# A change to a kernel

A Trainium2 kernel in raw Bass. Each change is traced through the code before it is run; then its result is given, and at the end why.

## The kernel

This version passes the check below. Parts that the changes do not touch are left out, as marked.

~~~python
import concourse.bass as bass
from concourse import mybir
from concourse.alu_op_type import AluOpType as ALU
from contextlib import ExitStack
def flamingo(nc, x, ctx_kv, g_xattn, g_ffn, Wq, bq, Wk, bk, Wv, bv, Wo, bo, w_router, w1, w2, w3, out):
    f32, f32r, i32, bf16 = mybir.dt.float32, mybir.dt.float32r, mybir.dt.int32, mybir.dt.bfloat16
    ACT, AX = mybir.ActivationFunctionType, mybir.AxisListType
    B, SQ, EMB = x.shape
    SK = ctx_kv.shape[2]
    HEADS, HD = 16, EMB // 16
    KC = 3
    KW = SK // KC
    P = 128
    DC = EMB // P
    PAIRS = HEADS // 2
    SKP = SK + 1
    QW = 2 * SQ
    KQ = SKP + QW
    LN_EPS = 1e-5
    ONE_ROW = 96
    NSLOT = 3
    NX = 16
    GB = 4
    NG = B // GB
    NE, _, F = w1.shape
    TOK = B * SQ
    TOP = 2
    FC = (F + P - 1) // P
    TILES = TOP * TOK // P + NE - 1
    PER_E = TOK // P
    ROWS = (NE * PER_E + NE) * P
    EARLY, SNAP = 28, 4
    TW = 64
    NS = 3
    NXG, NY = 6, 4
    NI, NIS, GATE = 16, 8, 19
    xn_dram = nc.dram_tensor("xn_scratch", (TOK + P, EMB), f32, kind="Internal").ap()
    table = nc.dram_tensor("slot_table", (ROWS, 2), i32, kind="Internal").ap()
    ctx = ExitStack()
    late = ExitStack()
    with ctx, late:
        def sb(name, shape, dt=f32):
            return ctx.enter_context(nc.sbuf_tensor(name, shape, dt))
        def sem(name):
            return ctx.enter_context(nc.semaphore(name))
# ... lines 46 to 61 left out
        KLO, QHI, KHI, QLO = 0, SKP, KQ, KQ + SKP
        v_sb = sb("v_sb", [KW, NSLOT, KC, HEADS, HD + 1])
        negmax = sb("negmax", [SQ, 2, 2, 4])
        negmax_t = sb("negmax_t", [8, 2, SQ], f32r)
        NP = 14
# ... lines 67 to 69 left out
        lg = sb("lg", [SQ, 2, GB, NE])
# ... lines 71 to 74 left out
        both = sb("both", [SQ, GB, NE], bf16)
# ... lines 76 to 82 left out
        before, ones = sb("before", [SQ, SQ], bf16), sb("ones", [SQ, SQ], bf16)
# ... lines 84 to 87 left out
        n_tiles, n_rest, ct_a, ct_b, n_gap = (sb(n, [1, NE]) for n in ("n_tiles", "n_rest", "ct_a", "ct_b", "n_gap"))
# ... lines 89 to 91 left out
        e_idx, s_idx, w_idx = (sb(n, [1, TW], i32) for n in ("e_idx", "s_idx", "w_idx"))
# ... lines 93 to 99 left out
        split = late.enter_context(nc.sbuf_tensor("split", [P, 2, DC, 2 * KQ], f32r))
        stack = late.enter_context(nc.sbuf_tensor("stack", [ONE_ROW + 1, NSLOT, PAIRS, KQ], f32r))
        ctx_l, ctx_h = (late.enter_context(nc.sbuf_tensor(n, [P, NSLOT, DC, SKP], f32r)) for n in ("ctx_l", "ctx_h"))
        ctx_raw = late.enter_context(nc.sbuf_tensor("ctx_raw", [P, DC, SK], f32))
        probs = late.enter_context(nc.sbuf_tensor("probs", [KW, NP, 4 * SQ], f32))
        late.close()
        w3_lo, w3_hi = sb("w3_lo", [P, NE, F]), sb("w3_hi", [P, NE, F])
        w2_sb = sb("w2_sb", [P, FC, NE, EMB])
# ... lines 108 to 112 left out
        ps = ctx.enter_context(nc.psum_tensor("ps", [P, 8, 512], f32))
        WARM = 56
        MAXB, EXPB, PVB, BA, BB_, BC = 0, 2, 4, 5, 6, 7
        XTB, AB, BB, HTB, YB = 0, 1, 2, 3, 4
# ... lines 117 to 119 left out
        s_w2h, s_w2l, s_htl = sem("s_w2h"), sem("s_w2l"), sem("s_htl")
# ... lines 121 to 136 left out
        s_max_ps, s_max, s_nm_ps, s_nm_t = (sem(n) for n in ("s_max_ps", "s_max", "s_nm_ps", "s_nm_t"))
# ... lines 138 to 142 left out
        s_xn2, s_xn2_ps, s_xn2_t, s_lg_ps, s_lg = (sem(n) for n in ("s_xn2", "s_xn2_ps", "s_xn2_t", "s_lg_ps", "s_lg"))
        s_xn2st = [sem(f"s_xn2st{n}") for n in range(GB)]
        s_wr_ps, s_wr_t = sem("s_wr_ps"), sem("s_wr_t")
        s_shift, s_rexp, s_both, s_cum, s_rank = (sem(n) for n in ("s_shift", "s_rexp", "s_both", "s_cum", "s_rank"))
# ... lines 147 to 150 left out
        s_tot, s_map = sem("s_tot"), sem("s_map")
        s_w13, s_w2 = sem("s_w13"), sem("s_w2")
# ... lines 153 to 157 left out
        FIRST, LAST = -3, B
        MAX_IN = (0, 1, 2, 3, 5, 7, 9, 10)
        MAP_AT = [(GB * SNAP + n, k) for n, k in ((8, 2), (8, 5), (9, 1), (9, 2), (9, 5), (11, 2), (11, 5), (12, 2), (12, 5), (13, 1), (13, 2), (13, 5))]
        SPLIT, PARTS = 4, 13
        SPARE = 32 * DC + 16 * (B - GB * (SNAP + 1))
        LG, RK, CT = 384, 400, 440
        UNITS = [list(range(n, n + GB)) for n in range(0, B, GB)]
        NU = len(UNITS)
        def routed_in(i):
            if i == B - 1:
                return NU - 2
            return (i - 6) // GB if i >= 6 and (i - 6) % GB == 0 and (i - 6) // GB < NU - 2 else None
        def settled_in(i):
            return (i - 7) // GB if i >= 7 and (i - 7) % GB == 0 and (i - 7) // GB < NU - 2 else None
        def placed_before(u):
            return TOP * sum(len(UNITS[n]) for n in range(u % 2, u, 2))
        def placed(n, g):
            return 16 * TOP * sum(len(UNITS[u]) for u in range(g, n, 2))
        def wait(eng, s, v):
            if v > 0:
                eng.wait_ge(s, v)
        def place_of(n):
            return (n - B) % NSLOT
        def max_banks(c, t):
            if c == 0 and t % 2:
                return EXPB, EXPB + 1
            return (BB_, BC) if c == B - 1 and t in (3, 5) else (MAXB, MAXB + 1)
        def stacked(n):
            return 256 * (n // NSLOT + 1) - (96 if n % NSLOT == 0 else 0)
        def live(n):
            return n if 0 <= n < B else None
        def raw_of(b):
            return ctx_raw[:, :, :] if b >= NSLOT else staged[1][:, DC * SK * b:DC * SK * b + DC * SK].rearrange("p (c s) -> p c s", c=DC)
        def w2_parts(e):
            n = F - P * (FC - 1)
            return [tuple(w[:, 0:FC - 1, e, :] for w in (w2_sb, w2_h, w2_l)), tuple(w[0:n, FC - 1, e, :] for w in (w2_sb, w2_h, w2_l))]
        def xrow(n):
            return xa[:, n % NX, :]
        def bc_e(ap):
            return ap.rearrange("p (b o) -> p b o", o=1).broadcast_to([SQ, GB, NE])
        def bc_b(ap):
            return ap.rearrange("p (o e) -> p o e", o=1).broadcast_to([SQ, GB, NE])
        block = ctx.enter_context(nc.Block())
        @block.sync
        def _(sp):
            def load_ctx(b):
                if b > NSLOT:
                    sp.wait_ge(s_clo, b)
                sp.dma_start(raw_of(b), ctx_kv[b, :, :].rearrange("(c p) s -> p c s", p=P)).then_inc(s_ctx[b % NSLOT], 16)
            def load_x(g):
                if g >= 4:
                    wait(sp, s_xn2, GB * (g - 3))
                    for n in range(GB):
                        wait(sp, s_x2st[n], 16 * (g - 3))
                sp.dma_start(xa[:, GB * g % NX:GB * g % NX + GB, :], x[GB * g:GB * g + GB, :, :].rearrange("b q d -> q b d")).then_inc(s_x[g % 4], 16)
# ... lines 213 to 215 left out
            sp.dma_start(wk_raw, Wk.rearrange("(k p) n -> p k n", p=P)).then_inc(s_wk, 16)
            sp.dma_start(bq_sb[:, :], bq.rearrange("(k p) -> p k", p=P), allow_slow_non_contiguous=True).then_inc(s_wq, 16)
            sp.dma_start(bk_sb[:, :], bk.rearrange("(k p) -> p k", p=P), allow_slow_non_contiguous=True).then_inc(s_wk, 16)
            sp.dma_start(wv_raw, Wv.rearrange("(k p) n -> p k n", p=P)).then_inc(s_wv, 16)
            load_ctx(1)
            load_ctx(2)
            def store_x2(b):
                wait(sp, s_st2, b + 1)
                sp.dma_start(out[SQ * b:SQ * b + SQ, :], xrow(b)).then_inc(s_x2st[b % GB], 16)
            def store_xn2(r):
                if r == GB * (SNAP + 1):
                    sp.wait_ge(s_spare, SPARE)
                sp.wait_ge(s_xn2 if r < B - 1 else s_xn2_end, min(r + 1, B - 1) if r < B - 1 else 1)
                sp.dma_start(xn_dram[SQ * r:SQ * r + SQ, :], xn2[:, r % GB, :]).then_inc(s_xn2st[r % GB], 16)
            def load_idx(t):
                at = sp.value_load(s_idx[0:1, t:t + 1], min_val=0, max_val=ROWS // P - 1)
                wait(sp, s_idx_in[t % NIS], 16 * (t // NIS))
                sp.dma_start(idx[:, t % NI, :], table.rearrange("(t p) c -> t p c", p=P)[bass.ds(at, 1), :, :].rearrange("t p c -> p (t c)")
                             ).then_inc(s_idx_in[t % NIS], 16)
            for i in range(FIRST, LAST + 1):
                s, a = live(i + 2), live(i + 3)
                if i == LAST - 2:
                    sp.wait_ge(s_map, 1)
                    for g in range(2):
                        sp.wait_ge(s_scat[g], placed(SNAP + 1, g))
                    sp.sem_inc(s_met_sp, 1)
                if a is not None and NSLOT - 1 <= a < B - 1:
# ... lines 243 to 248 left out
                    def from_high(g):
                        rows, pr = slice(32 * g, 32 * g + 32), slice(DC * g, DC * g + DC)
                        sp.dma_start(dst[0:32, pr, 0:SKP], src[rows, :, KHI:KHI + SKP]).then_inc(s_stack[s % NSLOT], 16)
                        sp.dma_start(dst[0:32, pr, SKP:KQ], src[rows, :, QHI:QHI + QW]).then_inc(s_stack[s % NSLOT], 16)
                    def from_low(g):
                        rows, pr = slice(32 * g, 32 * g + 32), slice(DC * g, DC * g + DC)
                        sp.dma_start(dst[32:64, pr, :], src[rows, :, KLO:KLO + KQ]).then_inc(s_stack[s % NSLOT], 16)
                        sp.dma_start(dst[64:96, pr, :], src[rows, :, KHI:KHI + KQ]).then_inc(s_stack[s % NSLOT], 16)
# ... lines 257 to 289 left out
                for n in (2 * i - 6, 2 * i - 5) if 3 <= i < 8 else (i + 2,) if 8 <= i < 14 else ():
                    sp.dma_start(w1_sb[:, n // NE, n % NE, :], w1[n % NE, P * (n // NE):P * (n // NE) + P, :]).then_inc(s_w13, 16)
                if i >= 7 and i % GB == 3 and (i + 9) // GB < NG:
                    load_x((i + 9) // GB)
                if i == LAST - 2:
                    sp.wait_ge(s_stack[(B - 1) % NSLOT], stacked(B - 1))
                    sp.wait_ge(s_w13, 16 * DC * NE)
                    for e in range(NE):
                        sp.dma_start(w3_lo[:, e, :], w3[e, 0:P, :]).then_inc(s_w13, 16)
                    sp.wait_ge(s_exp_ps, 12 * (B - 2) + 6)
                    sp.wait_ge(s_nmrow[0][(B - 1) % NSLOT], 32 * ((B - 1) // NSLOT + 1))
                    for e in range(NE):
                        if e == 3:
                            sp.wait_ge(s_exp_ps, 12 * (B - 1))
                        sp.dma_start(w3_hi[:, e, :], w3[e, P:2 * P, :]).then_inc(s_w13, 16)
                    for t in range(4):
                        load_idx(t)
                if i == LAST - 1:
                    sp.wait_ge(s_nmrow[1][(B - 1) % NSLOT], 32 * ((B - 1) // NSLOT + 1))
                    for c in range(FC):
                        n = min(P, F - P * c)
                        sp.dma_start(w2_sb[0:n, c, :, :], w2[:, P * c:P * c + n, :].rearrange("e p d -> p e d")).then_inc(s_w2, 16)
                    for t in range(4, NI):
                        load_idx(t)
            store_xn2(B - 2)
            store_x2(B - 1)
            store_xn2(B - 1)
            for t in range(TILES):
                sp.wait_ge(s_add[t % NIS], 16 * (t // NIS + 1))
                sp.sem_inc(s_done, 1)
                if t + NI < EARLY:
                    load_idx(t + NI)
                if t == GATE:
                    sp.wait_ge(s_map, 2)
                    for g in range(2):
# ... lines 325 to 331 left out
        def _(gp):
# ... lines 333 to 352 left out
            gp.wait_ge(s_msk, 1)
            def nm_rows(c, half):
                wait(gp, s_nm_t, 2 * c + half + 1)
                wait(gp, s_exp_ps, 12 * (c - NSLOT + 1))
                gp.sem_inc(s_met_gp, 1)
                dst = stack[ONE_ROW:ONE_ROW + 1, place_of(c), 4 * half:4 * half + 4, :].bitcast(f32)
                for h in range(2):
                    gp.dma_start(dst[:, :, SKP + SQ * h:SKP + SQ * h + SQ],
                                 negmax_t[4 * h:4 * h + 4, half, :].bitcast(f32)).then_inc(s_nmrow[half][c % NSLOT], 16)
            def stack_first():
                src, dst = split[:, 0, :, :].bitcast(f32), stack[:, place_of(0), :, :].bitcast(f32)
# ... lines 364 to 374 left out
            def place(u, j, k):
                gp.wait_ge(s_slots, u + 1)
                gp.sem_inc(s_met_gp, 1)
                gp.indirect_dma_start(table, bass.IndirectOffsetOnAxis(ap=slots_i[:, u % 2, GB * k + j:GB * k + j + 1], axis=0),
                                      pay[:, UNITS[u][j], k, :], None).then_inc(s_scat[u % 2], 16)
            def ctx_low(a):
                gp.wait_ge(s_chi, a + 1)
                gp.wait_ge(s_clo, a)
                gp.tensor_tensor(ctx_l[:, a % NSLOT, :, 0:SK], raw_of(a),
                                 ctx_h[:, a % NSLOT, :, 0:SK].bitcast(f32), ALU.subtract).then_inc(s_clo, 1)
            def queries(a):
                gp.wait_ge(s_q_raw, a + 1)
# ... lines 387 to 457 left out
            def stored(n_batches):
                for n in range(GB):
                    gp.wait_ge(s_xn2st[n], 16 * (n_batches // GB))
                    gp.wait_ge(s_x2st[n], 16 * (n_batches // GB))
                gp.sem_inc(s_met_gp, 1)
            def gather(t):
                gp.wait_ge(s_idx_in[t % NIS], 16 * (t // NIS + 1))
                wait(gp, s_xg_ps, t - NXG + 1)
                gp.sem_inc(s_met_gp, 1)
                gp.indirect_dma_start(xg[:, t % NXG, :], None, xn_dram, bass.IndirectOffsetOnAxis(ap=idx[:, t % NI, 0:1], axis=0)
                                      ).then_inc(s_xg[t % NXG], 16)
            def add(t):
                if t > 0:
                    done = gp.value_load(w_idx[0:1, t:t + 1], min_val=1, max_val=TILES)
                    gp.wait_ge(s_done, done)
                gp.wait_ge(s_y, t + 1)
                gp.sem_inc(s_met_gp, 1)
                gp.indirect_dma_start(out, bass.IndirectOffsetOnAxis(ap=idx[:, t % NI, 0:1], axis=0), y[:, t % NY, :], None,
                                      compute_op=ALU.add).then_inc(s_add[t % NIS], 16)
            AHEAD = 4
# ... lines 478 to 492 left out
        def _(act):
            def load_x(g):
                act.dma_start(xa[:, GB * g:GB * g + GB, :], x[GB * g:GB * g + GB, :, :].rearrange("b q d -> q b d")).then_inc(s_x[g], 16)
            def load_out_weights(g):
                for m in range(2):
                    act.dma_start(wo_sb[64 * g + 32 * m:64 * g + 32 * m + 32, :, :],
                                  Wo.rearrange("(m k g r) n -> m g r k n", m=2, k=2, g=2)[m, g, :, :, :]).then_inc(s_wo, 16)
                    act.dma_start(bv_col[64 * g + 32 * m:64 * g + 32 * m + 32, :],
                                  bv.rearrange("(m k g r) -> m g r k", m=2, k=2, g=2)[m, g, :, :], allow_slow_non_contiguous=True).then_inc(s_bv, 16)
            act.dma_start(gates_in[:, 0:1], g_xattn.rearrange("(a b) -> a b", a=1).broadcast_to([SQ, 1])).then_inc(s_gate, 16)
            act.dma_start(gates_in[:, 1:2], g_ffn.rearrange("(a b) -> a b", a=1).broadcast_to([SQ, 1])).then_inc(s_gate, 16)
# ... lines 504 to 506 left out
            def root1(g):
                act.wait_ge(s_half1, g + 1)
                act.activation(lnv1[:, :], half1[:, :], ACT.Ln, scale=-2.0).then_inc(s_ln1, 1)
                act.wait_ge(s_ln1, g + 1)
                act.activation(lnr1[:, :], lnv1[:, :], ACT.Exp, scale=-0.5).then_inc(s_rs1, 1)
            def turned(t):
                act.wait_ge(s_xg_ps, t + 1)
                wait(act, s_b, t - NS + 1)
                act.activation(xg_t[:, t % NS, :, :], ps[:, XTB, 0:DC * P], ACT.Copy).then_inc(s_xg_t, 1)
            def root2(r):
                act.wait_ge(s_half2, r + 1)
                act.activation(lnv2[:, :], half2[:, :], ACT.Ln, scale=-2.0).then_inc(s_ln2, 1)
                act.wait_ge(s_ln2, r + 1)
                act.activation(lnr2[:, :], lnv2[:, :], ACT.Exp, scale=-0.5).then_inc(s_rs2, 1)
            def route_exp(u):
                act.wait_ge(s_shift, u + 1)
                act.activation(r_exp[:, :], r_exp[:, :], ACT.Exp).then_inc(s_rexp, 1)
            def value_out(s, ch, bank):
                act.wait_ge(s_v_ps, KC * s + ch + 1)
                if ch == 0:
                    wait(act, s_pv, 4 * (s - NSLOT + 1))
                act.activation(v_sb[:, s % NSLOT, ch, :, 0:HD], ps[0:KW, bank, 0:EMB].rearrange("p (h d) -> p h d", d=HD), ACT.Copy).then_inc(s_v, 1)
            def ctx_high(a):
                act.wait_ge(s_ctx[a % NSLOT], 16 * (a // NSLOT + 1))
                wait(act, s_v_ps, KC * (a - NSLOT + 1))
                act.activation(ctx_h[:, a % NSLOT, :, 0:SK], raw_of(a), ACT.Copy).then_inc(s_chi, 1)
            act.wait_ge(s_x[0], 16)
            load_out_weights(0)
# ... lines 535 to 539 left out
            def step(i):
# ... lines 541 to 543 left out
                for k in range(12):
# ... lines 545 to 550 left out
                    if k == 10 and r is not None:
                        act.wait_ge(s_xn2_ps, r + 1)
                        wait(act, s_lg_ps, r - GB + 1)
                        act.activation(xn2_t[:, r % GB, :, :], ps[:, BC, 0:DC * SQ], ACT.Copy).then_inc(s_xn2_t, 1)
                    if b is not None:
# ... lines 556 to 572 left out
                    if k == 3 and a is not None:
                        act.wait_ge(s_xn_ps, a + 1)
                        wait(act, s_q_ps, a)
                        act.activation(xn_t[:, :, :], ps[:, BB_, P:P + DC * SQ], ACT.Copy).then_inc(s_xn_t, 1)
                    if k in ((7, 9) if i == FIRST else (4, 9)) and a is not None:
                        m = k // 9
                        act.wait_ge(s_k_ps, DC * a + m + 1)
                        if a >= 2:
                            act.wait_ge(s_stack[(a - 2) % NSLOT], stacked(a - 2))
                        act.activation(split[:, a % 2, m, KHI:KHI + SK], ps[:, BB_ if m else BC, 0:SK], ACT.Identity, bias=bk_sb[:, m:m + 1]).then_inc(s_khi, 1)
                    if k == 6 and a is not None:
                        act.wait_ge(s_q_ps, a + 1)
# ... lines 585 to 607 left out
                    if k == 10 and i == B - 1:
                        turned(0)
            def negmax_out(c, half, bank):
                act.wait_ge(s_nm_ps, 2 * c + half + 1)
                if c > 0:
                    act.wait_ge(s_nmrow[half][(c - 1) % NSLOT], 32 * ((c - 1) // NSLOT + 1))
                act.activation(negmax_t[:, half, :], ps[0:8, bank, 0:SQ], ACT.Copy).then_inc(s_nm_t, 1)
            def third_batch():
                value_out(0, 2, BC)
                act.wait_ge(s_xn_ps, 3)
                act.activation(xn_t[:, :, :], ps[:, BB_, P:P + DC * SQ], ACT.Copy).then_inc(s_xn_t, 1)
                act.wait_ge(s_q_ps, 3)
                act.wait_ge(s_qhi, 2)
# ... lines 621 to 625 left out
                for m in range(DC):
                    act.wait_ge(s_k_ps, 2 * DC + m + 1)
                    act.activation(split[:, 0, m, KHI:KHI + SK], ps[:, BB_ if m else BC, 0:SK], ACT.Identity, bias=bk_sb[:, m:m + 1]).then_inc(s_khi, 1)
            for i in range(FIRST, LAST):
                step(i)
# ... lines 631 to 634 left out
            def attention_out(e):
                act.wait_ge(s_pv, 4 * e + 4)
                act.wait_ge(s_ot_ps, e)
                act.activation(pv_t[:, :, :], ps[:, PVB, 0:4 * SQ], ACT.Copy).then_inc(s_pv_t, 1)
            def out_turned(e):
                act.wait_ge(s_on_ps, e + 1)
                act.wait_ge(s_o_ps, e)
                act.activation(o_t[:, :, :], ps[:, BA, 0:DC * SQ], ACT.Copy).then_inc(s_o_t, 1)
            def norm_turned(r):
                act.wait_ge(s_xn2_ps, r + 1)
                act.wait_ge(s_lg_ps, r - GB + 1)
                act.activation(xn2_t[:, r % GB, :, :], ps[:, BC, 0:DC * SQ], ACT.Copy).then_inc(s_xn2_t, 1)
            root2(B - 2)
            route_exp(NU - 2)
            for t in range(TILES + 1):
# ... lines 650 to 655 left out
                if t > 0:
                    act.wait_ge(s_h_ps, t)
                    wait(act, s_y_ps, t - 1)
                    if t - 1 < PARTS:
                        act.activation(h_t[:, :, :], ps[:, HTB, 0:FC * P], ACT.Copy).then_inc(s_h_t, 1)
                    else:
                        act.activation(ht_h[:, :, :], ps[:, HTB, 0:FC * P].rearrange("p (c q) -> p c q", c=FC), ACT.Copy).then_inc(s_h_t, 1)
                if 0 <= t - SPLIT < NE:
                    if t == SPLIT:
                        act.wait_ge(s_pv, 4 * B)
                        act.wait_ge(s_w2, 16 * FC)
                    for raw, high, low in w2_parts(t - SPLIT):
                        act.activation(high, raw, ACT.Copy).then_inc(s_w2h, 1)
# ... lines 669 to 674 left out
                if t == 1:
                    out_turned(B - 1)
                if t == 2:
                    act.preload_act_table_set("natural_log_exp_and_others")
                    root2(B - 1)
                if t == 4:
                    act.preload_act_table_set("natural_log_exp_and_others")
                    route_exp(NU - 1)
        @block.vector
        def _(dve):
            chain = [0]
            def link(ins):
                chain[0] += 1
                ins.then_inc(s_link, 1)
                dve.wait_ge(s_link, chain[0])
            def ctx_low(a):
                dve.wait_ge(s_chi, a + 1)
                dve.tensor_tensor(ctx_l[:, a, :, 0:SK], raw_of(a), ctx_h[:, a, :, 0:SK].bitcast(f32),
                                  ALU.subtract).then_inc(s_clo, 1)
            def weight_low(raw, low, high, n):
                dve.wait_ge(s_whi, n)
                dve.tensor_tensor(low[:, :, :], raw, high[:, :, :].bitcast(f32), ALU.subtract).then_inc(s_wlo, 1)
            def rows_of(g, rows):
                dve.wait_ge(s_x[g % 4], 16 * (g // 4 + 1))
                for n in rows:
                    last = dve.bn_stats(st1[:, n, :], xrow(GB * g + n))
                link(last)
                for n in rows:
                    last = dve.bn_aggr(mv1[:, g % 2, n, :], st1[:, n, :])
                if GB - 1 in rows:
                    link(last)
                    halve1(g)
            def halve1(g):
                dve.tensor_scalar(half1[:, :], mv1[:, g % 2, :, 1], LN_EPS, -0.5, ALU.add, ALU.mult).then_inc(s_half1, 1)
            def polish1(g):
                dve.wait_ge(s_rs1, g + 1)
                link(dve.tensor_tensor(lnt1[:, :], lnr1[:, :], lnr1[:, :], ALU.mult))
                link(dve.tensor_tensor(lnt1[:, :], lnt1[:, :], half1[:, :], ALU.mult))
                dve.scalar_tensor_tensor(out=rstd1[:, g % 2, :], in0=lnt1[:, :], scalar=1.5, in1=lnr1[:, :], op0=ALU.add,
                                         op1=ALU.mult).then_inc(s_rstd1, 1)
                dve.wait_ge(s_rstd1, g + 1)
            def polish2(r):
                dve.wait_ge(s_rs2, r + 1)
                link(dve.tensor_tensor(lnt2[:, :], lnr2[:, :], lnr2[:, :], ALU.mult))
                link(dve.tensor_tensor(lnt2[:, :], lnt2[:, :], half2[:, :], ALU.mult))
                dve.scalar_tensor_tensor(out=rstd2[:, r % 2:r % 2 + 1], in0=lnt2[:, :], scalar=1.5, in1=lnr2[:, :], op0=ALU.add,
                                         op1=ALU.mult).then_inc(s_rstd2, 1)
# ... lines 722 to 728 left out
                def over_e(ap):
                    return ap.rearrange("p (b o) -> p b o", o=1).broadcast_to([SQ, n, NE])
                def over_b(ap):
                    return ap.rearrange("p (o e) -> p o e", o=1).broadcast_to([SQ, n, NE])
# ... lines 733 to 798 left out
            def step(i):
# ... lines 800 to 803 left out
                for k in range(12):
# ... lines 805 to 825 left out
                        dve.wait_ge(s_rsum, e + 1)
                        wait(dve, s_on_ps, e)
                        dve.tensor_tensor(o_nat[:, :].rearrange("p (h d) -> p h d", d=HD), heads[:, :, 0:HD],
                                          rsum[:, :].rearrange("p (h o) -> p h o", o=1).broadcast_to([SQ, HEADS, HD]), ALU.mult).then_inc(s_o_nat, 1)
                    if k == 10 and e is not None:
                        dve.wait_ge(s_o_ps, e + 1)
                        dve.wait_ge(s_xb, e + 1)
                        dve.scalar_tensor_tensor(out=xrow(e), in0=ps[0:SQ, BA, 0:EMB], scalar=tanh_g[:, 0:1], in1=xrow(e),
                                                 op0=ALU.mult, op1=ALU.add).then_inc(s_x2, 1)
                    if k in (5, 10) and a is not None:
                        m = k // 10
                        dve.wait_ge(s_khi, DC * a + m + 1)
                        dve.scalar_tensor_tensor(out=split[:, a % 2, m, KLO:KLO + SK], in0=ps[:, BB_ if m else BC, 0:SK], scalar=bk_sb[:, m:m + 1],
                                                 in1=split[:, a % 2, m, KHI:KHI + SK].bitcast(f32), op0=ALU.add,
                                                 op1=ALU.subtract).then_inc(s_klo, 1)
                    if k in MAX_IN and c is not None:
                        t = MAX_IN.index(k)
                        half, p4 = t // 4, t % 4
                        dve.wait_ge(s_max_ps, 8 * c + t + 1)
                        if p4 == 0:
                            wait(dve, s_nm_ps, 2 * c + half - 1)
                        m1, m2 = max_banks(c, t)
                        dve.tensor_reduce(negmax[:, half, :, p4], ps[0:SQ, m1:m2 + 1, 0:SK], axis=AX.X, op=ALU.max, negate=True).then_inc(s_max, 1)
                    if k == 10 and e is not None:
                        dve.wait_ge(s_x2, e + 1)
                        dve.bn_stats(st2[:, :], xrow(e)).then_inc(s_st2, 1)
                    if k == 5 and i == -1:
                        dve.wait_ge(s_tanh, 1)
                        dve.wait_ge(s_bo, 16)
                        link(dve.tensor_scalar(bo_gated[:, :], bo_sb, tanh_g[:, 0:1], None, ALU.mult))
                        dve.wait_ge(s_bv, 64)
                        for n in range(DC):
                            last = dve.tensor_scalar(o_t[:, n, :], head_rows[:, 0:1].broadcast_to([P, SQ]), 0.0, bv_col[:, n:n + 1], ALU.mult, ALU.add)
                        last.then_inc(s_bvb, 1)
                    if k == 9 and i == -1:
                        dve.wait_ge(s_bo_ps, 1)
                        dve.scalar_tensor_tensor(out=bo_gated[:, :], in0=ps[0:SQ, BA, 0:EMB], scalar=tanh_g[:, 0:1], in1=bo_gated[:, :],
                                                 op0=ALU.mult, op1=ALU.add).then_inc(s_bog, 1)
                    if k == 1 and r is not None:
                        polish2(r)
                    if k == 5 and i % GB == 0 and 1 <= i // GB + 1 < NG:
                        polish1(i // GB + 1)
                    if i == -2 and k == 8:
                        rows_of(1, (0, 1))
                    if i == -1 and k == 11:
                        rows_of(1, (2, 3))
                    if i >= 0 and i % GB == 1 and (i + 7) // GB < NG and k == 1:
                        rows_of((i + 7) // GB, (0, 1))
                    if i >= 0 and i % GB == 3 and (i + 5) // GB < NG and k in (1, 2):
                        rows_of((i + 5) // GB, (k + 1,))
                    if k == 11 and e is not None:
                        dve.wait_ge(s_st2, e + 1)
                        wait(dve, s_xn2, e - 1)
                        link(dve.bn_aggr(mv2[:, e % 2, :], st2[:, :]))
                        dve.tensor_scalar(half2[:, :], mv2[:, e % 2, 1:2], LN_EPS, -0.5, ALU.add, ALU.mult).then_inc(s_half2, 1)
                    if k == 11 and i == GB * SNAP + 7:
                        dve.wait_ge(s_tot, 1)
                        link(dve.tensor_copy(n_rest[:, :], ps[0:1, BB_, CT:CT + NE]))
                    if (i, k) in MAP_AT:
                        early_map(MAP_AT.index((i, k)))
                    if k == 11 and r is not None:
                        dve.wait_ge(s_lg_ps, r + 1)
                        dve.tensor_copy(lg[:, r // GB % 2, r % GB, :], ps[0:SQ, BB_, LG:LG + NE]).then_inc(s_lg, 1)
                    if routed is not None and k == (2 if i == B - 1 else 1):
                        dve.wait_ge(s_lg, GB * routed + GB)
                        route(routed, 0)
                    if routed is not None and k == (5 if i == B - 1 else 2):
                        route(routed, 1)
                    if routed is not None and k == 5:
                        route(routed, 6)
                    if i == B - 1 and k == 8:
                        route(routed, 2)
                    if routed is not None and k == 11:
                        route(routed, 3)
                    if settled is not None and k == 1:
                        route(settled, 2)
                    if settled is not None and k == 5:
                        route(settled, 4)
# ... lines 904 to 906 left out
                if i == -2:
                    for m in range(DC):
                        dve.wait_ge(s_khi, 2 * DC + m + 1)
                        dve.scalar_tensor_tensor(out=split[:, 0, m, KLO:KLO + SK], in0=ps[:, BB_ if m else BC, 0:SK], scalar=bk_sb[:, m:m + 1],
                                                 in1=split[:, 0, m, KHI:KHI + SK].bitcast(f32), op0=ALU.add, op1=ALU.subtract).then_inc(s_klo, 1)
                if i == 2:
                    dve.wait_ge(s_iota, 1)
# ... lines 914 to 919 left out
            def counted(of, limits):
                counts = of.rearrange("p (e o) -> p e o", o=1).broadcast_to([1, NE, PER_E])
                link(dve.tensor_tensor(n_cmp[:, :, :], counts, limits[:, :].rearrange("p (o n) -> p o n", o=1).broadcast_to([1, NE, PER_E]), ALU.is_gt))
            def partial(src, part):
                old, new = (ct_a, ct_b) if part % 2 else (ct_b, ct_a)
                if part == 0:
                    link(dve.tensor_copy(ct_a[:, :], src[:, :]))
                else:
                    d = 1 << part - 1
                    dve.tensor_copy(new[:, 0:d], old[:, 0:d])
                    link(dve.tensor_tensor(new[:, d:NE], old[:, d:NE], old[:, 0:NE - d], ALU.add))
            def summed(src):
                for part in range(4):
                    partial(src, part)
                return ct_b
            def over_t(ap, n):
                return ap.rearrange("p (o e) -> p o e", o=1).broadcast_to([1, n, NE])
            def compared(ends, n, at):
                link(dve.tensor_tensor(e_cmp[:, 0:n, :], over_t(ends, n), at[:, 0:n].rearrange("p (t o) -> p t o", o=1).broadcast_to([1, n, NE]), ALU.is_le))
            def scaled(out, factors, n):
                link(dve.tensor_tensor(out[:, 0:n, :], e_cmp[:, 0:n, :], over_t(factors, n), ALU.mult))
            def added(out, parts, n):
                link(dve.tensor_reduce(out[:, 0:n], parts[:, 0:n, :], axis=AX.X, op=ALU.add))
            def early_map(part):
                n = EARLY
                if part == 0:
                    counted(n_rest[:, :], floors)
                    link(dve.tensor_reduce(n_tiles[:, :], n_cmp[:, :, :], axis=AX.X, op=ALU.add))
                if part in (1, 2):
                    partial(n_tiles, 2 * part - 2)
                    partial(n_tiles, 2 * part - 1)
                if part == 3:
                    link(dve.tensor_scalar(taken_c[:, :], ct_b[:, :], float(EARLY), None, ALU.min))
                    dve.memset(taken[:, NE:NE + 1], 0.0)
                if part == 4:
                    dve.tensor_copy(taken[:, 0:1], taken_c[:, 0:1])
                    link(dve.tensor_tensor(taken[:, 1:NE], taken_c[:, 1:NE], taken_c[:, 0:NE - 1], ALU.subtract))
                    link(dve.tensor_scalar(n_gap[:, :], taken[:, 0:NE], -1.0, float(PER_E), ALU.mult, ALU.add))
                if part == 5:
                    compared(taken_c[:, :], n, tile_no)
                if part == 6:
                    added(e_tile, e_cmp, n)
                    dve.tensor_copy(e_idx[:, 0:n], e_tile[:, 0:n])
                if part == 7:
                    scaled(e_mul, n_gap[:, :], n)
                if part == 8:
                    added(s_tile, e_mul, n)
                if part == 9:
                    scaled(e_mul, taken[:, 0:NE], n)
                    link(dve.tensor_tensor(s_tile[:, 0:n], s_tile[:, 0:n], tile_no[:, 0:n], ALU.add))
                if part == 10:
                    added(w_tile, e_mul, n)
                    dve.tensor_copy(s_idx[:, 0:n], s_tile[:, 0:n])
                if part == 11:
                    link(dve.tensor_scalar(w_tile[:, 0:n], w_tile[:, 0:n], 1.0, None, ALU.max))
                    dve.tensor_copy(w_idx[:, 0:n], w_tile[:, 0:n]).then_inc(s_map, 1)
            def late_map(part):
                rest = TILES - EARLY
                if part == 0:
                    dve.wait_ge(s_tot, 2)
                    counted(ps[0:1, BC, 0:NE], thresh)
                    link(dve.tensor_reduce(n_tiles[:, :], n_cmp[:, :, :], axis=AX.X, op=ALU.add))
# ... lines 982 to 993 left out
                if part == 2:
# ... lines 995 to 1003 left out
                    dve.tensor_copy(s_idx[:, EARLY:TILES], s_tile[:, 0:rest])
                    dve.tensor_copy(w_idx[:, EARLY:TILES], w_tile[:, 0:rest]).then_inc(s_map, 1)
            def heads_out(e):
                dve.wait_ge(s_ot_ps, e + 1)
                heads = ps[0:SQ, BA, :].rearrange("p (h c) -> p h c", c=32)
                dve.reciprocal(rsum[:, :], heads[:, :, HD]).then_inc(s_rsum, 1)
                dve.wait_ge(s_rsum, e + 1)
                dve.wait_ge(s_on_ps, e)
                dve.tensor_tensor(o_nat[:, :].rearrange("p (h d) -> p h d", d=HD), heads[:, :, 0:HD],
                                  rsum[:, :].rearrange("p (h o) -> p h o", o=1).broadcast_to([SQ, HEADS, HD]), ALU.mult).then_inc(s_o_nat, 1)
            def residual(e):
                dve.wait_ge(s_o_ps, e + 1)
                dve.wait_ge(s_xb, e + 1)
                dve.scalar_tensor_tensor(out=xrow(e), in0=ps[0:SQ, BA, 0:EMB], scalar=tanh_g[:, 0:1], in1=xrow(e),
                                         op0=ALU.mult, op1=ALU.add).then_inc(s_x2, 1)
                dve.wait_ge(s_x2, e + 1)
                dve.bn_stats(st2[:, :], xrow(e)).then_inc(s_st2, 1)
                dve.wait_ge(s_st2, e + 1)
                dve.wait_ge(s_xn2, e - 1)
                link(dve.bn_aggr(mv2[:, e % 2, :], st2[:, :]))
                dve.tensor_scalar(half2[:, :], mv2[:, e % 2, 1:2], LN_EPS, -0.5, ALU.add, ALU.mult).then_inc(s_half2, 1)
            def last_norm(r):
                polish2(r)
                dve.wait_ge(s_rstd2, r + 1)
                dve.wait_ge(s_xn2_ps, r - GB + 1)
                dve.wait_ge(s_xn2st[r % GB], 16 * (r // GB))
                dve.tensor_scalar(xn2[:, r % GB, :], xrow(r), mv2[:, r % 2, 0:1], rstd2[:, r % 2:r % 2 + 1], ALU.subtract, ALU.mult).then_inc(s_xn2_end, 1)
            def take_logits(r):
                dve.wait_ge(s_lg_ps, r + 1)
                dve.tensor_copy(lg[:, r // GB % 2, r % GB, :], ps[0:SQ, BB_, LG:LG + NE]).then_inc(s_lg, 1)
            for i in range(FIRST, LAST):
                step(i)
            polish2(B - 2)
            for t in range(TILES + 1):
                if t == 2:
                    residual(B - 1)
                if t - 1 >= PARTS:
                    dve.wait_ge(s_h_t, t)
                    dve.tensor_tensor(ht_l[:, :, :], ps[:, HTB, 0:FC * P].rearrange("p (c q) -> p c q", c=FC), ht_h[:, :, :].bitcast(f32),
                                      ALU.subtract).then_inc(s_htl, 1)
                if t < TILES:
                    dve.wait_ge(s_silu, t + 1)
# ... lines 1046 to 1055 left out
                if t == 3:
                    take_logits(B - 1)
                    dve.wait_ge(s_lg, B)
                    route(NU - 1, 0)
                if t > 0:
# ... lines 1061 to 1083 left out
        def _(pe):
# ... lines 1085 to 1087 left out
            def exps(b, k):
# ... lines 1089 to 1091 left out
                if k == 0 and b == 0:
                    pe.wait_ge(s_max, 8)
                if k % 6 == 0:
                    pe.wait_ge(s_nmrow[k // 6][b % NSLOT], 32 * (b // NSLOT + 1))
# ... lines 1096 to 1131 left out
            def value_proj(s, ch, bank):
                for j, (c, w) in enumerate(((ctx_h, wv_h), (ctx_l, wv_h), (ctx_h, wv_l))):
                    for n in range(DC):
                        last = pe.matmul(ps[0:KW, bank, 0:EMB], c[:, s % NSLOT, n, KW * ch:KW * ch + KW], w[:, n, :],
                                         start=(j + n == 0), stop=(j + n == DC + 1))
                last.then_inc(s_v_ps, 1)
            def key_proj(a, m, bank):
                for j, (w, c) in enumerate(((wk_h, ctx_h), (wk_l, ctx_h), (wk_h, ctx_l))):
                    for n in range(DC):
                        last = pe.matmul(ps[:, bank, 0:SKP], w[:, n, P * m:P * m + P], c[:, a % NSLOT, n, :],
                                         start=(j + n == 0), stop=(j + n == DC + 1))
                last.then_inc(s_k_ps, 1)
            def negmax_turn(c, half, bank):
                pe.wait_ge(s_max, 8 * c + 4 * half + 4)
                pe.transpose(ps[0:8, bank, 0:SQ], negmax[:, half, :, :].rearrange("p a b -> p (a b)"), ident[0:SQ, 0:SQ]).then_inc(s_nm_ps, 1)
            def turn2(r, bank):
                for m in range(DC):
                    last = pe.transpose(ps[:, bank, SQ * m:SQ * m + SQ], xn2[:, r % GB, P * m:P * m + P], ident[0:SQ, 0:SQ])
                last.then_inc(s_xn2_ps, 1)
            def logits(r, bank, col):
                pe.wait_ge(s_xn2_t, r + 1)
                for m in range(DC):
                    last = pe.matmul(ps[0:SQ, bank, col:col + NE], xn2_t[:, r % GB, m, :], wr_t[:, m, :], start=(m == 0), stop=(m == DC - 1))
                last.then_inc(s_lg_ps, 1)
            def ranks(u, bank):
                n = len(UNITS[u])
# ... lines 1158 to 1171 left out
            def step(i):
# ... lines 1173 to 1176 left out
                for k in range(12):
                    if k == 1 and (a is not None or b is not None):
                        if i >= 3:
                            pe.wait_ge(s_lg, i - 2)
                            if settled_in(i) is not None:
                                pe.wait_ge(s_slot, settled_in(i) + 1)
# ... lines 1183 to 1281 left out
                    if k == 9 and r is not None:
# ... lines 1283 to 1289 left out
                        if i == B - 2:
                            pe.wait_ge(s_max, 8 * (B - 1) + 6)
                        turn2(r, BC)
                    if k == 9 and e is not None:
# ... lines 1294 to 1299 left out
                    if k == 10 and i == B - 1:
                        pe.wait_ge(s_max, 8 * B)
                        turn_rows(0)
                    if k == 11 and s is not None:
# ... lines 1304 to 1308 left out
                    if k == 11 and r is not None:
# ... lines 1310 to 1313 left out
                        else:
                            pe.wait_ge(s_lg, i - 2)
                        if routed is not None:
                            ranks(routed, BB_)
                        logits(r, BB_, LG)
                        if i == GB * SNAP + 7:
                            pe.wait_ge(s_cum, SNAP + 1)
                            pe.matmul(ps[0:1, BB_, CT:CT + NE], ones[:, 0:1], cum[:, SNAP % 2, :], start=True, stop=True).then_inc(s_tot, 1)
            def turn_rows(t):
                pe.wait_ge(s_xg[t % NXG], 16 * (t // NXG + 1))
                wait(pe, s_xg_t, t)
                for k in range(DC):
                    last = pe.transpose(ps[:, XTB, P * k:P * k + P], xg[:, t % NXG, P * k:P * k + P], ident[:, :])
                last.then_inc(s_xg_ps, 1)
# ... lines 1328 to 1350 left out
            def attention_out(e):
                pe.wait_ge(s_x2, e)
                pe.wait_ge(s_pv_t, e + 1)
                for g in range(4):
                    last = pe.transpose(ps[0:SQ, BA, P * g:P * g + P], pv_t[:, g, :], ident[:, :])
                last.then_inc(s_ot_ps, 1)
            def out_turned(e):
                pe.wait_ge(s_o_nat, e + 1)
                for m in range(DC):
                    last = pe.transpose(ps[:, BA, SQ * m:SQ * m + SQ], o_nat[:, P * m:P * m + P], ident[0:SQ, 0:SQ])
                last.then_inc(s_on_ps, 1)
            def out_proj(e):
                pe.wait_ge(s_o_t, e + 1)
                for n in range(DC):
                    last = pe.matmul(ps[0:SQ, BA, 0:EMB], o_t[:, n, :], wo_sb[:, n, :], start=(n == 0), stop=(n == DC - 1))
                last.then_inc(s_o_ps, 1)
            def total():
                pe.wait_ge(s_cum, NU)
                pe.matmul(ps[0:1, BC, 0:NE], ones[:, 0:1], cum[:, (NU - 1) % 2, :], start=True, stop=True).then_inc(s_tot, 1)
            pe.wait_ge(s_map, 1)
            pe.wait_ge(s_hpad, 1)
            def inner(t, w, bank, e, s):
                for k in range(DC):
                    last = pe.matmul(ps[:, bank, 0:F], xg_t[:, t % NS, k, :], w[k][:, bass.ds(e, 1), :].rearrange("p e f -> p (e f)"),
                                     start=(k == 0), stop=(k == DC - 1))
                last.then_inc(s, 1)
            e_m = None
            for t in range(TILES + 1):
                o, m, x1 = t - 1, t, t + 1
                e_o = e_m
                if m < TILES:
                    e_m = pe.value_load(e_idx[0:1, m:m + 1], min_val=0, max_val=NE - 1)
                    if m == 0:
                        pe.wait_ge(s_w13, 16 * DC * NE)
                    pe.wait_ge(s_xg_t, m + 1)
                    wait(pe, s_silu, m)
                    inner(m, (w1_sb[:, 0], w1_sb[:, 1]), AB, e_m, s_a)
                if o >= 0:
                    pe.wait_ge(s_h, o + 1)
                    wait(pe, s_h_t, o)
                    wait(pe, s_htl, o - PARTS)
                    for c in range(FC):
                        last = pe.transpose(ps[:, HTB, P * c:P * c + P], h[:, P * c:P * c + P], ident[:, :])
                    last.then_inc(s_h_ps, 1)
                if t == 2:
                    out_proj(B - 1)
                if t == 3:
                    pe.wait_ge(s_xn2_t, B - 1)
                    pe.wait_ge(s_xn2_end, 1)
                    turn2(B - 1, BC)
                if t == 5:
                    pe.wait_ge(s_x2, B)
                    ranks(NU - 1, BA)
# ... lines 1404 to 1420 left out
                if t == 1:
                    out_turned(B - 1)
                    pe.wait_ge(s_slot, NU - 1)
                    pe.wait_ge(s_lg, B - 2)
                    logits(B - 2, BB_, LG)
                if t == 3:
                    pe.wait_ge(s_lg, B - 1)
                    logits(B - 1, BB_, LG)
                if o >= 0:
                    if o == 0:
                        pe.wait_ge(s_w2, 16 * FC)
                        pe.wait_ge(s_pv_t, B)
                    pe.wait_ge(s_h_t, o + 1)
                    wait(pe, s_y, o)
                    if o == PARTS:
                        pe.wait_ge(s_w2l, 2 * NE)
                    wait(pe, s_htl, o - PARTS + 1)
                    terms = ((h_t, w2_sb),) if o < PARTS else ((ht_h, w2_h), (ht_h, w2_l), (ht_l, w2_h))
                    for j, (ht, w) in enumerate(terms):
                        for c in range(FC):
                            n = min(P, F - P * c)
                            last = pe.matmul(ps[:, YB, 0:EMB], ht[0:n, c, :], w[0:n, c, bass.ds(e_o, 1), :].rearrange("p e d -> p (e d)"),
                                             start=(j + c == 0), stop=(j == len(terms) - 1 and c == FC - 1))
                    last.then_inc(s_y_ps, 1)
_INS = ['x', 'ctx_1024', 'g_xattn', 'g_ffn', 'L0_xattn_Wq', 'L0_xattn_bq', 'L0_xattn_Wk', 'L0_xattn_bk', 'L0_xattn_Wv',
        'L0_xattn_bv', 'L0_xattn_Wo', 'L0_xattn_bo', 'L0_ffn_w_router', 'L0_ffn_w1', 'L0_ffn_w2', 'L0_ffn_w3']
def kernel(**inputs):
    import numpy as np
    import concourse.bacc as bacc
    from concourse.bass_utils import run_bass_kernel_spmd
    nc = bacc.Bacc("TRN2", target_bir_lowering=False, num_devices=1)
    arrays, args = {}, []
    for name in _INS:
        a = inputs[name]
        if name == 'ctx_1024':
# ... lines 1456 to 1458 left out
        args.append(nc.dram_tensor(f"in_{name}_dram", a.shape, mybir.dt.from_np(a.dtype), kind="ExternalInput").ap())
    b, q, d = inputs['x'].shape
    args.append(nc.dram_tensor("out_0_dram", (b * q + 128, d), mybir.dt.float32, kind="ExternalOutput").ap())
# ... lines 1462 to 1465 left out
~~~

## The check

Each version is built for the chip and then run in the instruction-level simulator with its race detector on. The run must end, and the outputs must be finite and agree with the reference within bounds. A version can fail by a data race, a semaphore race, a deadlock, NaN or inf, wrong values, a read of memory that it has not written, or a refusal by the build. The simulator fills memory that was never written with NaN and refuses most reads of bytes that still belong to an earlier tile.

## Change 1, to the kernel above

~~~diff
--- before.py
+++ after.py
@@ -302,11 +302,12 @@
                         if e == 3:
                             sp.wait_ge(s_exp_ps, 12 * (B - 1))
                         sp.dma_start(w3_hi[:, e, :], w3[e, P:2 * P, :]).then_inc(s_w13, 16)
+                    sp.dma_start(w2_sb[:, 0, :, :], w2[:, 0:P, :].rearrange("e p d -> p e d")).then_inc(s_w2, 16)
                     for t in range(4):
                         load_idx(t)
                 if i == LAST - 1:
                     sp.wait_ge(s_nmrow[1][(B - 1) % NSLOT], 32 * ((B - 1) // NSLOT + 1))
-                    for c in range(FC):
+                    for c in range(1, FC):
                         n = min(P, F - P * c)
                         sp.dma_start(w2_sb[0:n, c, :, :], w2[:, P * c:P * c + n, :].rearrange("e p d -> p e d")).then_inc(s_w2, 16)
                     for t in range(4, NI):
@@ -687,6 +688,13 @@
                 chain[0] += 1
                 ins.then_inc(s_link, 1)
                 dve.wait_ge(s_link, chain[0])
+            def maximum(c, t):
+                half, p4 = t // 4, t % 4
+                dve.wait_ge(s_max_ps, 8 * c + t + 1)
+                if p4 == 0:
+                    wait(dve, s_nm_ps, 2 * c + half - 1)
+                m1, m2 = max_banks(c, t)
+                dve.tensor_reduce(negmax[:, half, :, p4], ps[0:SQ, m1:m2 + 1, 0:SK], axis=AX.X, op=ALU.max, negate=True).then_inc(s_max, 1)
             def ctx_low(a):
                 dve.wait_ge(s_chi, a + 1)
                 dve.tensor_tensor(ctx_l[:, a, :, 0:SK], raw_of(a), ctx_h[:, a, :, 0:SK].bitcast(f32),
@@ -838,14 +846,8 @@
                         dve.scalar_tensor_tensor(out=split[:, a % 2, m, KLO:KLO + SK], in0=ps[:, BB_ if m else BC, 0:SK], scalar=bk_sb[:, m:m + 1],
                                                  in1=split[:, a % 2, m, KHI:KHI + SK].bitcast(f32), op0=ALU.add,
                                                  op1=ALU.subtract).then_inc(s_klo, 1)
-                    if k in MAX_IN and c is not None:
-                        t = MAX_IN.index(k)
-                        half, p4 = t // 4, t % 4
-                        dve.wait_ge(s_max_ps, 8 * c + t + 1)
-                        if p4 == 0:
-                            wait(dve, s_nm_ps, 2 * c + half - 1)
-                        m1, m2 = max_banks(c, t)
-                        dve.tensor_reduce(negmax[:, half, :, p4], ps[0:SQ, m1:m2 + 1, 0:SK], axis=AX.X, op=ALU.max, negate=True).then_inc(s_max, 1)
+                    if k in MAX_IN and c is not None and (k > 0 or c == 0):
+                        maximum(c, MAX_IN.index(k))
                     if k == 10 and e is not None:
                         dve.wait_ge(s_x2, e + 1)
                         dve.bn_stats(st2[:, :], xrow(e)).then_inc(s_st2, 1)
@@ -873,19 +875,21 @@
                         rows_of((i + 7) // GB, (0, 1))
                     if i >= 0 and i % GB == 3 and (i + 5) // GB < NG and k in (1, 2):
                         rows_of((i + 5) // GB, (k + 1,))
+                    if k == 11 and i == GB * SNAP + 7:
+                        dve.wait_ge(s_tot, 1)
+                        link(dve.tensor_copy(n_rest[:, :], ps[0:1, BB_, CT:CT + NE]))
+                    if k == 11 and r is not None:
+                        dve.wait_ge(s_lg_ps, r + 1)
+                        dve.tensor_copy(lg[:, r // GB % 2, r % GB, :], ps[0:SQ, BB_, LG:LG + NE]).then_inc(s_lg, 1)
+                    if k == 11 and i >= -1 and live(i + 2) is not None:
+                        maximum(i + 2, 0)
                     if k == 11 and e is not None:
                         dve.wait_ge(s_st2, e + 1)
                         wait(dve, s_xn2, e - 1)
                         link(dve.bn_aggr(mv2[:, e % 2, :], st2[:, :]))
                         dve.tensor_scalar(half2[:, :], mv2[:, e % 2, 1:2], LN_EPS, -0.5, ALU.add, ALU.mult).then_inc(s_half2, 1)
-                    if k == 11 and i == GB * SNAP + 7:
-                        dve.wait_ge(s_tot, 1)
-                        link(dve.tensor_copy(n_rest[:, :], ps[0:1, BB_, CT:CT + NE]))
                     if (i, k) in MAP_AT:
                         early_map(MAP_AT.index((i, k)))
-                    if k == 11 and r is not None:
-                        dve.wait_ge(s_lg_ps, r + 1)
-                        dve.tensor_copy(lg[:, r // GB % 2, r % GB, :], ps[0:SQ, BB_, LG:LG + NE]).then_inc(s_lg, 1)
                     if routed is not None and k == (2 if i == B - 1 else 1):
                         dve.wait_ge(s_lg, GB * routed + GB)
                         route(routed, 0)
@@ -1374,17 +1378,19 @@
                     last = pe.matmul(ps[:, bank, 0:F], xg_t[:, t % NS, k, :], w[k][:, bass.ds(e, 1), :].rearrange("p e f -> p (e f)"),
                                      start=(k == 0), stop=(k == DC - 1))
                 last.then_inc(s, 1)
-            e_m = None
+            e_m, e_next = None, pe.value_load(e_idx[0:1, 0:1], min_val=0, max_val=NE - 1)
             for t in range(TILES + 1):
                 o, m, x1 = t - 1, t, t + 1
                 e_o = e_m
                 if m < TILES:
-                    e_m = pe.value_load(e_idx[0:1, m:m + 1], min_val=0, max_val=NE - 1)
+                    e_m = e_next
                     if m == 0:
                         pe.wait_ge(s_w13, 16 * DC * NE)
                     pe.wait_ge(s_xg_t, m + 1)
                     wait(pe, s_silu, m)
                     inner(m, (w1_sb[:, 0], w1_sb[:, 1]), AB, e_m, s_a)
+                    if x1 < TILES:
+                        e_next = pe.value_load(e_idx[0:1, x1:x1 + 1], min_val=0, max_val=NE - 1)
                 if o >= 0:
                     pe.wait_ge(s_h, o + 1)
                     wait(pe, s_h_t, o)
@@ -1434,9 +1440,10 @@
                     wait(pe, s_y, o)
                     if o == PARTS:
                         pe.wait_ge(s_w2l, 2 * NE)
-                    wait(pe, s_htl, o - PARTS + 1)
                     terms = ((h_t, w2_sb),) if o < PARTS else ((ht_h, w2_h), (ht_h, w2_l), (ht_l, w2_h))
                     for j, (ht, w) in enumerate(terms):
+                        if j == 2:
+                            pe.wait_ge(s_htl, o - PARTS + 1)
                         for c in range(FC):
                             n = min(P, F - P * c)
                             last = pe.matmul(ps[:, YB, 0:EMB], ht[0:n, c, :], w[0:n, c, bass.ds(e_o, 1), :].rearrange("p e d -> p (e d)"),
~~~

### Trace

1. Hunks in order.
- SP, `i == LAST - 2`: the load of `w2_sb[:, 0, :, :]` is issued here, +16 on `s_w2`. At `LAST - 1` the loop becomes `range(1, FC)`.
- DVE: the inline max becomes `maximum(c, t)`, touching `negmax`, `s_max_ps`, `s_nm_ps`, `s_max` and banks from `max_banks`.
- DVE, k in MAX_IN: t=0 runs at k=0 only for c=0.
- DVE, k=11: the `n_rest` and `lg` copies move ahead of the bn_aggr/`half2` pair, with `maximum(i + 2, 0)` in between.
- PE tail: `e_idx` is value-loaded one tile ahead into `e_next`.
- PE tail: the `s_htl` wait moves to just before term j=2.

2. Does `w2_sb` keep its total and its rows? `w2_parts` uses rows 0:P for chunks 0..FC-2, so chunk 0 is a full 128 rows and `w2[:, 0:P, :]` matches the old n = min(P, F). There is one DMA early and FC-1 later, 16·FC in total. The printed consumers, ACT and PE, wait `16 * FC`, the full sum, so no partial count can pass. The Trainium skill's DMA page warns that, with two DMAs in flight on one semaphore, a count below their total can pass before either has fully landed; here only the total is awaited.

3. Does chunk 0 land on bytes still in use? `late.close()` frees split, stack, ctx_l, ctx_h, ctx_raw and probs, and `w2_sb` reuses that space. The old chunk waited additionally for `s_nmrow[1]` of batch B-1. The new one follows, on SP, `stacked(B - 1)`, `s_exp_ps` at 12·(B-1), from e == 3, and `s_nmrow[0]` of B-1. Users by place: `place_of(B-1)` = 2, B-2 is 1, B-3 is 0. At 12·(B-1) places 0 and 1 are finished, and split was copied out by `stacked(B-1)`. Place 2 is read by the exps of B-1, of which those from k = 6 on come after `s_nmrow[1]` as well, since `exps(b, 6)` waits for that very value. A chunk on place 2 would therefore not have been covered by the removed wait either.

4. What could finish between the two points, so that only the old wait covered it? `s_nmrow[1]` follows `s_max` 8·B, the max matmuls of B-1 over stack place 2, which stays live afterwards. The ctx buffers feed projections for s = i+2, ending at i = B-3, ahead of the exps of B-2 in PE order; the skill says matmuls complete in program order, so `s_exp_ps` 12·(B-1) covers those. probs stays in use until `s_pv` 4·B under either wait. Nothing printed becomes free only in the interval. Exact offsets cannot be formed, as sizes are left out. The step closes on the `s_exp_ps` wait.

5. Are all max reductions still issued once and in order? At i=-1, c=0 does t=0 at k=0, then k = 1,2,3,5,7,9,10 give t=1..7, and k=11 gives `maximum(1, 0)`. At i=0, c=1 skips k=0 and does t=1..7, then k=11 handles c=2. At i=B-3, `live(B-1)` gives the last t=0; at i=B-2 `live(B)` is None. `s_max` grows 8, 9, …, 16, 17 in the same order, ending at 8·B.

6. Is `negmax` overwritten early? For c=1, t=0, `wait(dve, s_nm_ps, 1)` holds until half 0 of batch 0 has been transposed. For c=i+2 the value is 2i+3, half 0 of batch i+1, available after `s_max` 8(i+1)+4, which DVE passed at k=3. This closes. The banks are MAXB and MAXB+1, guarded by `s_max_ps` 8c+1.

7. Can the earlier blocking wait close a cycle? DVE at k=11 of step i now needs PE to have issued max t=0 of i+2. Instructions behind it are `half2(e)`, `route(routed, 3)`, and, at k=0 and k=1 of step i+1, later work. PE at k=11 has a wait for `s_lg` only in an `else` branch, and at i=23 waits `s_cum`; the `lg` and `n_rest` copies stand ahead of `maximum`, so those are met. PE at k=1 of step i+1 waits `s_lg` at i-1 in the new numbering and, on settled steps, `s_slot`. If `s_slot` comes from route part 3, the max matmul has to precede k=1 on PE. Previously DVE consumed t=0 at its k=0, which suggests that PE issues it by k=0, yet the maxes lines and PE step are left out.

8. The same question for ACT: `root2` waits `s_half2`, now behind the maximum. ACT's `xn2_t` copy is at k=10 and feeds PE's logits at k=11. If `root2(e)` stood before an exp that PE needs before t=0, a cycle would exist; its position in ACT's step is not printed. `polish2(r)` runs at k=1 of the next step, so `root2` may sit around k=11 or k=0. This stays an unproven possibility; no printed line forms the cycle.

9. Does the moved `half2` lose an order? `s_st2`, `s_xn2` e-1 and the `link` travel with it, and `mv2`/`half2` keep their consumers behind `s_half2`. `n_rest` stays ahead of `early_map`; (23, 11) is not in MAP_AT, whose first entry is (24, 2).

10. `e_next`: index 0 is loaded after `pe.wait_ge(s_map, 1)`, and `early_map` part 10 and 11 follow part 6's `e_idx[0:28]`. `e_o = e_m` is taken before `e_m = e_next`, so tile o keeps its expert; at t=TILES `e_m` is unchanged and `e_o` is the last. `x1 < TILES` bounds the last load.

11. Index 28 is now read at t=27 instead of t=28. Is late_map finished? The printed PE lines show no `s_map` 2 wait. By t=27 PE has passed `s_silu` 27 and `s_h` 26 (o=25). SP holds index loads from 28 on behind `s_map` 2 at GATE = 19. DVE's late_map call is left out, but `ranks(NU - 1)` at t=5 and GATE=19 place it well before tile 25, and DVE's later tile work follows in its FIFO. If `s_h` comes from DVE, this covers the read; that producer is on an unprinted line.

12. `s_htl`: for o = 13, terms 0 and 1 read only `ht_h`, ready by `s_h_t` 14. Term 2 reads `ht_l` after `s_htl` 1. HTB is rewritten only after `wait(pe, s_htl, o - PARTS)`, still in place. YB stays open during the wait, but DVE reads HTB, another bank, and its input needs only `s_h_t`. For o<13 only j=0 exists. No cycle.

13. Weighing: counts, values and operands are preserved in every printed line. The riskiest access is the early `w2_sb` chunk, closed by `s_exp_ps` 12·(B-1) as step 4 shows. The residual risk is first a deadlock at `maximum(i + 2, 0)`, then a race on `e_idx[28]`; both depend on unseen lines. A pass is forecast.

Verdict before the run: it passes the check (chance of passing: 71 in 100).

### Result

The version passed the check. It also gave the right result on a Trainium2 chip.

## Why change 1 passed

A near version failed with a data race:

~~~text
PsumBankConflict: PSUM bank conflict (core 0): DVE READ(ps) and the earlier PE WRITE(ps) both use PSUM bank 6, partitions 0-31, and nothing orders them: the earlier instruction is PE instruction #3452 and engine DVE is only synchronized with PE instructions through #3451.
Prior Instruction I-15417 :  PE Matmult wait:S[s_cum]>=5 out=[dt.float32@ps_set+3512:[[4096, 1], [1, 8]]] in=[dt.bfloat16@cum_set:[[16, 112], [1, 8]], dt.bfloat16@ones_set:[[112, 112], [1, 1]]] start_tensor_calc=True stop_tensor_calc=True tile_size=(128, 32) tile_position=(0, 0)  update:S[s_tot]++1
[cut]
~~~

From that version to this one:

~~~diff
--- before.py
+++ after.py
@@ -876,4 +876,7 @@
                     if i >= 0 and i % GB == 3 and (i + 5) // GB < NG and k in (1, 2):
                         rows_of((i + 5) // GB, (k + 1,))
+                    if k == 11 and i == GB * SNAP + 7:
+                        dve.wait_ge(s_tot, 1)
+                        link(dve.tensor_copy(n_rest[:, :], ps[0:1, BB_, CT:CT + NE]))
                     if k == 11 and r is not None:
                         dve.wait_ge(s_lg_ps, r + 1)
@@ -886,7 +889,4 @@
                         link(dve.bn_aggr(mv2[:, e % 2, :], st2[:, :]))
                         dve.tensor_scalar(half2[:, :], mv2[:, e % 2, 1:2], LN_EPS, -0.5, ALU.add, ALU.mult).then_inc(s_half2, 1)
-                    if k == 11 and i == GB * SNAP + 7:
-                        dve.wait_ge(s_tot, 1)
-                        link(dve.tensor_copy(n_rest[:, :], ps[0:1, BB_, CT:CT + NE]))
                     if (i, k) in MAP_AT:
                         early_map(MAP_AT.index((i, k)))
@@ -1391,6 +1391,4 @@
                     inner(m, (w1_sb[:, 0], w1_sb[:, 1]), AB, e_m, s_a)
                     if x1 < TILES:
-                        if x1 == EARLY:
-                            pass
                         e_next = pe.value_load(e_idx[0:1, x1:x1 + 1], min_val=0, max_val=NE - 1)
                 if o >= 0:
~~~

The change could most easily have broken at k == 11 of i = GB * SNAP + 7 = 23, where it moves two DVE copies out of bank BB_ = 6. There PE runs `logits(r, BB_, LG)` and then the `s_tot` matmul into the same bank at CT. `s_lg_ps` marks only the logits; `s_tot` marks the later write.

In this version `dve.wait_ge(s_tot, 1)` and the `n_rest` copy stand ahead of the `lg` copy. DVE therefore reads bank 6 only after both PE writes. The kernel before the change had the same order.

The near version put the `s_tot` wait after the `lg` copy, `maximum` and `half2`. Its message names the PE write that waits `s_cum` >= 5 and increments `s_tot`, at offset 3512 = 6 * 512 + 440, as instruction #3452. DVE was synchronized only through #3451, likely the last logits matmul, so the DVE read is likely the `lg` copy; the printed part does not name it.

The rule comes from the message, and the Trainium skill's PSUM page agrees: PE writes and DVE reads of one bank and 32-partition quadrant must be ordered, even at disjoint columns such as 384 and 440. The other deleted lines are an inert `pass`.

The trace in hindsight. The forecast was right, but the trace missed the deciding place. Step 9 checked `n_rest` only against `early_map`; no step tested the `lg` read against the `s_tot` matmul in bank 6, and step 13 named the `w2_sb` chunk as riskiest.

Step 7's "so those are met" does not follow for `s_cum`, though the pass shows that the wait was met: the `lg` copy increments `s_lg` and the `n_rest` copy `s_link`, neither `s_cum`, whose producer is not printed.

The other numbers recount correctly. Steps 7, 8 and 11 rested on left-out lines (step, route, the late_map call); the pass settles for this run the possible deadlock at `maximum(i + 2, 0)` and the early read of `e_idx[28]`. Step 4 could not form offsets; the pass shows no race there.

To carry over. When PSUM reads are reordered, check each read against every PE write issued into the same bank and quadrant, not just the write of its own columns, and see that each pair is ordered: the wait for the write precedes the read, or PE waits for the read before it writes.
